# A change to a kernel

A Trainium2 kernel in raw Bass. Each change is traced through the code before it is run; then its result is given, and at the end why.

## The inputs

From the reference program:

~~~python
kernel_name = 'mk_conv_seq_d2_conv_nhwc512_r4_d6e3ec'
~~~

The reference program's inputs, by name, type and shape:

~~~text
x: float32 [8, 32, 32, 128]
L0_conv_ln_scale: float32 [128]
L0_conv_ln_bias: float32 [128]
L0_conv_w_qkv: float32 [128, 384]
L0_conv_b_qkv: float32 [384]
L0_conv_w_out: float32 [128, 128]
L0_conv_b_out: float32 [128]
L1_conv_Win: float32 [128, 128]
L1_conv_b_in: float32 [128]
L1_conv_Wq: float32 [128, 128]
L1_conv_Wk: float32 [128, 128]
L1_conv_Wv: float32 [128, 128]
L1_conv_g1: float32 [128]
L1_conv_be1: float32 [128]
L1_conv_g2: float32 [128]
L1_conv_be2: float32 [128]
L1_conv_Wf1: float32 [128, 256]
L1_conv_bf1: float32 [256]
L1_conv_Wf2: float32 [256, 128]
L1_conv_bf2: float32 [128]
L1_conv_Wout: float32 [128, 128]
L1_conv_bout: float32 [128]
~~~

## The kernel

This version passes the check below. Parts that the changes do not touch are left out, as marked.

~~~python
import concourse.bass as bass
from concourse import mybir
from contextlib import ExitStack
P = 128
IMAGES, SIDE, C = 8, 32, 128
T = SIDE * SIDE
TILES = T // P
HALF = 512
HEADS, HD = 8, 16
PAIRS = HEADS // 2
PARTS = 3
ROWS1 = PARTS * 2 * HD
MROW = PARTS * HD
STEPS = PAIRS * TILES
POOL = 4
GRID = SIDE // POOL
POS = GRID * GRID
TOPK = 16
FF = 2 * C
SCALE = HD ** -0.5
SAFE_SQUARES = 60 / SCALE * 2 / 1.02
LN0_EPS, LN1_EPS = 1e-6, 1e-3
RSQRT_MAGIC = float(0x5F3759DF)
AT_LN0, AT_XN, AT_Q, AT_K, AT_V, AT_TOKX = 2, (8, 10), (11, 12), (13, 14), (15, 16), (18, 19)
AT_BOUND, AT_FLAG = (20, 21, 24, 26), 27
AT_AT, AT_TOK, AT_T, AT_Q1, AT_PK, AT_SC, AT_RT, AT_RB = 2, 4, 7, 7, 9, (11, 12, 13, 14), 15, 16
AT_SEL, AT_S2, AT_E2, AT_PT, AT_TOK2, AT_TT2, AT_T2 = 17, 18, 18, 20, 21, 23, 27
AT_FF, AT_GELU, AT_OUT = (28, 29), 29, (30, 31)
WARM = {AT_TOK: 4, AT_T: 28, AT_PK: 8, AT_SC[0]: 36, AT_SEL: 8, AT_PT: 16, AT_T2: 22, AT_OUT[0]: 8}
WAKE = 24
BEFORE = 15
AFTER = 38
TURNS_0 = PAIRS - 1 + BEFORE
TURNS = PAIRS + BEFORE
KQ_TURN = 6 + sum(TILES * j + 1 <= AT_K[1] for j in range(1, PAIRS))
V_TURN = 8 + sum(TILES * j + 1 <= AT_V[1] for j in range(1, PAIRS))
BEFORE_STEPS = 21
AFTER_STEPS = 45
FIRST_STEPS = 17
def two_layers(nc, x, ln_scale, ln_bias, w_qkv, b_qkv, w_out, b_out, Win, b_in, Wq, Wk, Wv, g1, be1, g2, be2,
               Wf1, bf1, Wf2, bf2, Wout, bout, out):
    fp32, f32r, bf16, i32 = mybir.dt.float32, mybir.dt.float32r, mybir.dt.bfloat16, mybir.dt.int32
    ALU = mybir.AluOpType
    ACT = mybir.ActivationFunctionType
    AX = mybir.AxisListType
# ... lines 46 to 48 left out
    with ExitStack() as ctx:
        def sb(name, shape, dt=fp32):
            return ctx.enter_context(nc.sbuf_tensor(name, shape, dt))
        def sem(name):
            return ctx.enter_context(nc.semaphore(name))
# ... lines 54 to 64 left out
        tok_bias, out_bias = sb("tok_bias", [P, C]), sb("out_bias", [P, C])
        win_sum, all_ones = sb("win_sum", [P, C]), sb("all_ones", [P, P])
        ident = sb("ident", [P, P])
        head_mask = sb("head_mask", [P, HEADS])
        below = sb("below", [POS, POS])
        iota_i, iota_f = sb("iota_i", [POS, TOPK], i32), sb("iota_f", [POS, TOPK])
        ones_row, ones_col = sb("ones_row", [1, POS]), sb("ones_col", [P, 1])
        X, xn = sb("X", [P, TILES, C]), sb("xn", [P, TILES, C])
        xhT, xnT = sb("xhT", [P, T]), sb("xnT", [P, T])
        squares, head_mask_b = sb("squares", [P, 2, T], bf16), sb("head_mask_b", [P, HEADS], bf16)
        peak, above, flag = sb("peak", [HEADS, 8]), sb("above", [P, 1]), sb("flag", [1, 1], i32)
        st0, ln0 = sb("st0", [P, TILES, 6]), sb("ln0", [P, 8, TILES])
        tokx_new, tokx = sb("tokx_new", [P, TILES, C]), sb("tokx", [P, TILES, C])
        qh, ql, kh, kl = (sb(n, [P, T], f32r) for n in ("qh", "ql", "kh", "kl"))
        v_new = sb("v_new", [P, TILES, C])
        Qs = sb("Qs", [P, PAIRS, T], f32r)
        Ks = sb("Ks", [P, PAIRS, T], f32r)
# ... lines 82 to 105 left out
        S = ctx.enter_context(nc.psum_tensor("S", [P, 2, T], fp32))
        O = ctx.enter_context(nc.psum_tensor("O", [P, HALF], fp32))
        A = ctx.enter_context(nc.psum_tensor("A", [P, HALF], fp32))
        BC = [ctx.enter_context(nc.psum_tensor(f"BC{i}", [P, HALF], fp32)) for i in range(2)]
        qkv_in, fold_in, weights_in = sem("qkv_in"), sem("fold_in"), sem("weights_in")
        first_filled = sem("first_filled")
        first_act, first_dve = sem("first_act"), sem("first_dve")
        first_steps = sem("first_steps")
        consts = sem("consts")
        vsetup = sem("vsetup")
# ... lines 116 to 120 left out
        a_filled, a_drained = sem("a_filled"), sem("a_drained")
# ... lines 122 to 124 left out
        before_done = sem("before_done")
        att_done = sem("att_done")
        after_done = sem("after_done")
        squares_first, squares_ready = sem("squares_first"), sem("squares_ready")
# ... lines 129 to 138 left out
        out_done = sem("out_done")
        sp_passed, pool_passed, pe_passed, dve_passed = sem("sp_passed"), sem("pool_passed"), sem("pe_passed"), sem("dve_passed")
        STACK_DMAS = 2 * (2 * PARTS + 1)
        MAX_TILES = HEADS * TILES
        QKV_DMAS, FOLD_DMAS, WEIGHT_DMAS = 6, 8, 10 + PARTS
        STACK1_DMAS = PAIRS * PARTS
        FIRST_FLAG, FIRST_DVE = 11, 13
        FIRST = [A, O, BC[0], BC[1], S[:, 0, 0:HALF], S[:, 0, HALF:T], S[:, 1, 0:HALF], S[:, 1, HALF:T]]
        def next_turn(turns):
            turns[1] += 1
            return turns[0] + turns[1]
        def half(t, h):
            return t[:, h * HALF:(h + 1) * HALF]
        def tiles4(t, h):
            return t[:, 4 * h:4 * h + 4, :]
        def flat4(t, h):
            return tiles4(t, h).rearrange("p a c -> p (a c)")
        def wait_for_flag(eng, base):
            if isinstance(base, int) and base == 0:
                eng.wait_ge(first_dve, FIRST_FLAG)
            else:
                eng.wait_ge(a_drained, base)
        block = ctx.enter_context(nc.Block())
        @block.sync
        def _(sp):
            def load_x(n):
                if not (isinstance(n, int) and n == 0):
                    sp.wait_ge(xn_ready, n)
                src = x_v[n] if isinstance(n, int) else x_v[bass.ds(n, 1)].rearrange("o p t c -> (o p) t c")
                sp.dma_start(X[:, :, :], src).then_inc(x_in, 16)
# ... lines 169 to 186 left out
            def row_maximum(n):
                sp.wait_ge(mneg_ready, n + 1)
                for h in range(HEADS):
                    r = 64 * (h % 2) + MROW
                    sp.dma_start(Qs[r:r + 1, h // 2, :].rearrange("o (t q) -> o t q", t=TILES).bitcast(fp32),
                                 mneg[h * TILES:(h + 1) * TILES, :].bitcast(fp32)).then_inc(mrow_in, 16)
            def stack1(n):
                for part, q in enumerate((q1h, q1h, q1l)):
                    if part == 0:
                        for h in range(2):
                            sp.wait_ge(b_drained[h], n * (AFTER // 2) + 4)
                    if part == 2:
                        sp.wait_ge(q1l_ready, n + 1)
                    for j in range(PAIRS):
                        r = 2 * HD * j
                        sp.dma_start(Q1s[2 * HD * part:2 * HD * (part + 1), j, :].bitcast(fp32), q[r:r + 2 * HD, :].bitcast(fp32))\
                            .then_inc(q1_stacked, 16)
            def store(n):
                dst = out_v[n] if isinstance(n, int) else out_v[bass.ds(n, 1)].rearrange("o p t c -> (o p) t c")
                for h in range(2):
                    sp.wait_ge(b_drained[h], (n + 1) * (AFTER // 2))
                    sp.dma_start(dst[:, 4 * h:4 * h + 4, :], tiles4(Y, h)).then_inc(out_done, 16)
# ... lines 209 to 219 left out
            def key_ones(j):
                for a in range(2):
                    r = 64 * a + MROW
                    sp.dma_start(Ks[r:r + 1, j, :].bitcast(fp32), k_ones[:, :]).then_inc(stack_in[j], 16)
# ... lines 224 to 234 left out
            def image(n, base, first=False, last=False, load=True):
                wait_for_flag(sp, base)
                sp.sem_inc(sp_passed, 1)
                with sp.If(sp.value_load(flag[0:1, 0:1], min_val=0, max_val=HEADS) > 0):
                    row_maximum(n)
                with sp.Else():
                    sp.sem_inc(mrow_in, 16 * HEADS)
                k_turn = base + (0 if first else 1) + KQ_TURN
                if load and not last:
                    load_x(n + 2)
                if not first:
                    stack1(n - 1)
                if not last:
                    for j in range(PAIRS - 1):
                        stack(n + 1, j, a_drained, k_turn - 2, k_turn)
                if not first:
                    store(n - 1)
                if not last:
                    stack(n + 1, PAIRS - 1, a_drained, k_turn - 2, k_turn)
# ... lines 254 to 262 left out
        def _(pool):
            def wait(signal, value):
                pool.wait_ge(signal, value)
                pool.sem_inc(pool_passed, 1)
            def step(n, ins):
                ins.then_inc(consts, 1)
                pool.wait_ge(consts, n)
# ... lines 270 to 284 left out
            def normalise(dst, src, ln, ready, need, done):
                wait(ready, need)
                for t in range(TILES):
                    ins = pool.tensor_scalar(dst[:, t, :], src[:, t, :], ln[:, 0, t:t + 1], ln[:, 1, t:t + 1],
                                             ALU.subtract, ALU.mult)
                ins.then_inc(done, 1)
            def place_v(n, j, v_drained, turns):
                wait(v_drained, turns)
                if not (isinstance(n, int) and n == 0):
                    wait(pv_done, STEPS * (n - 1) + TILES * (j + 1))
                pool.tensor_copy(Va[:, :, 2 * j:2 * j + 2, 0:HD],
                                 v_new[:, :, 2 * HD * j:2 * HD * (j + 1)].rearrange("p t (h d) -> p t h d", h=2))\
                    .then_inc(va_ready, 1)
            def means_share(n):
                wait(fold_added, 3)
                wait(ln0_ready, n + 1)
                if not (isinstance(n, int) and n == 0):
                    wait(tokx_moved, n)
                for t in range(TILES):
                    ins = pool.tensor_scalar(tokx_new[:, t, :], win_sum[:, :], ln0[:, 0, t:t + 1], None, ALU.mult)
                ins.then_inc(means_ready, 1)
            def square(n, k_turn):
                wait(a_drained, k_turn)
                for i, part in enumerate((qh, kh)):
                    ins = pool.tensor_tensor(squares[:, i, :], part[:, :].bitcast(fp32), part[:, :].bitcast(fp32), ALU.mult)
                ins.then_inc(squares_ready, 1)
            def q1_rest(n):
                wait(b_drained[0], n * (AFTER // 2) + 4)
                wait(b_drained[1], n * (AFTER // 2) + 4)
                if not (isinstance(n, int) and n == 0):
                    wait(q1_stacked, 16 * STACK1_DMAS * n)
                pool.tensor_tensor(q1l[:, :], q1T[:, :], q1h[:, :].bitcast(fp32), ALU.subtract).then_inc(q1l_ready, 1)
# ... lines 317 to 319 left out
            def image(n, base, first=False, last=False):
                v_turn = base + (0 if first else 1) + V_TURN
                if not first:
                    place_v(n, PAIRS - 1, a_drained, base)
                    wait(b_drained[1], (n - 1) * (AFTER // 2) + 2)
                if first:
                    wait(first_dve, FIRST_DVE)
                else:
                    wait(a_drained, base)
                pool.tensor_tensor(tokx[:, :, :], tokx_new[:, :, :], tok_bias[:, :].unsqueeze(1).to_broadcast([P, TILES, C]),
                                   ALU.add).then_inc(tokx_moved, 1)
                if not last:
                    normalise(xn, X, ln0, ln0_ready, n + 2, xn_ready)
                if not first:
                    q1_rest(n - 1)
                if not last:
                    square(n + 1, v_turn - V_TURN + KQ_TURN)
                    means_share(n + 1)
                    place_v(n + 1, 0, a_drained, v_turn)
                    place_v(n + 1, 1, a_drained, v_turn)
                    place_v(n + 1, 2, a_drained, v_turn)
# ... lines 341 to 346 left out
        def _(pe):
            def b_turn(n, k):
                b, before = k % 2, n * (AFTER // 2) + k // 2
                if not (isinstance(before, int) and before == 0):
                    pe.wait_ge(b_drained[b], before)
                return BC[b], b_filled[b]
            def b_ready(n, k):
                pe.wait_ge(b_drained[k % 2], n * (AFTER // 2) + k // 2 + 1)
            def a_turn(turns):
                k = next_turn(turns)
                if not (isinstance(k, int) and k == 1):
                    pe.wait_ge(a_drained, k - 1)
            def before_tasks(n, turns, s):
                if s in AT_XN:
                    h = AT_XN.index(s)
                    pe.wait_ge(xn_ready, n + 1)
                    a_turn(turns)
                    for t in range(4):
                        mm = pe.transpose(A[:, t * P:(t + 1) * P], xn[:, 4 * h + t, :], ident[:, :])
                    mm.then_inc(a_filled, 1)
                if s in AT_Q + AT_K:
                    c, h = (0, AT_Q.index(s)) if s in AT_Q else (C, AT_K.index(s))
                    a_turn(turns)
                    pe.matmul(A[:, :], wqkv_s[:, c:c + C], half(xnT, h), start=True, stop=True).then_inc(a_filled, 1)
                if s in AT_V:
                    a_turn(turns)
                    by_token(A, a_filled, [(xnT, wqkv_s[:, 2 * C:3 * C])], AT_V.index(s))
                if s in AT_TOKX:
                    a_turn(turns)
                    by_token(A, a_filled, [(xhT, win_s[:, :])], AT_TOKX.index(s))
                if s in AT_BOUND:
                    i, h = divmod(AT_BOUND.index(s), 2)
                    pe.wait_ge(squares_ready, n)
                    a_turn(turns)
                    pe.matmul(A[0:HEADS, :], head_mask_b[:, :], squares[:, i, h * HALF:(h + 1) * HALF],
                              start=True, stop=True).then_inc(a_filled, 1)
                if s == AT_FLAG:
                    pe.wait_ge(before_done, n * BEFORE_STEPS)
                    a_turn(turns)
                    pe.matmul(A[0:1, 0:1], above[:, :], ones_col[:, :], start=True, stop=True).then_inc(a_filled, 1)
            def row_maxima(n):
                for j in range(PAIRS):
                    pe.wait_ge(stack_in[j], 32 + 16 * STACK_DMAS * (n + 1))
                if not (isinstance(n, int) and n == 0):
                    pe.wait_ge(probs_ready, 2 * STEPS * n)
                for t in range(TILES):
                    for h in range(HEADS):
                        k = t * HEADS + h
                        if not (isinstance(n, int) and n == 0 and k < 2):
                            pe.wait_ge(max_drained, MAX_TILES * n + k - 1)
                        r = 64 * (h % 2)
                        for c in range(2):
                            mm = pe.matmul(S[:, k % 2, c * HALF:(c + 1) * HALF],
                                           Qs[r:r + MROW, h // 2, t * P:(t + 1) * P],
                                           Ks[r:r + MROW, h // 2, c * HALF:(c + 1) * HALF], start=True, stop=True)
                        mm.then_inc(max_filled, 1)
                pe.wait_ge(max_drained, MAX_TILES * (n + 1))
                pe.sem_inc(pe_passed, 1)
                pe.transpose(S[0:MAX_TILES, 0, 0:P], mx[:, :], ident[:, :]).then_inc(max_turned, 1)
                pe.wait_ge(mneg_ready, n + 1)
                pe.wait_ge(mrow_in, 16 * HEADS * (n + 1))
            def scores(n, s, c):
                j, kb = s // TILES, s % TILES
                before = 2 * STEPS * n + 2 * s + c - 1
                if not (isinstance(before, int) and before <= 0):
                    pe.wait_ge(probs_ready, before)
                if kb == 0 and c == 0:
                    pe.wait_ge(stack_in[j], 32 + 16 * STACK_DMAS * (n + 1))
                for a in range(2):
                    head = slice(64 * a, 64 * a + MROW + 1)
                    mm = pe.matmul(S[:, c, a * HALF:(a + 1) * HALF], Ks[head, j, kb * P:(kb + 1) * P],
                                   Qs[head, j, c * HALF:(c + 1) * HALF], start=True, stop=True)
                mm.then_inc(scores_ready, 1)
            def weighted(n, s):
                j, kb = s // TILES, s % TILES
# ... lines 422 to 426 left out
                for a in range(2):
                    for c in range(2):
                        r = 32 * (2 * a + c)
                        mm = pe.matmul(O[r:r + 32, :], Va[:, kb, 2 * j + a, :], Pr[:, s % 2, c, a * HALF:(a + 1) * HALF],
                                       start=(kb == 0), stop=(kb == TILES - 1))
                mm.then_inc(pv_done, 1)
            def turn_o(n, j, turns):
                pe.wait_ge(o_copied, PAIRS * n + j + 1)
                a_turn(turns)
                for t in range(4):
                    mm = pe.transpose(A[:, t * P:(t + 1) * P], Ot[:, t * P:(t + 1) * P], ident[:, :])
                mm.then_inc(a_filled, 1)
            def turn4(bank, filled, src, h):
                for t in range(4):
                    mm = pe.transpose(bank[:, t * P:(t + 1) * P], src[:, 4 * h + t, :], ident[:, :])
                mm.then_inc(filled, 1)
            def by_token(bank, filled, pairs, h):
                for t in range(4):
                    c = (4 * h + t) * P
                    for i, (lhs, w) in enumerate(pairs):
                        mm = pe.matmul(bank[:, t * P:(t + 1) * P], lhs[:, c:c + P], w, start=(i == 0),
                                       stop=(i == len(pairs) - 1))
                mm.then_inc(filled, 1)
            def after_tasks(n, s, attn_turn):
# ... lines 451 to 524 left out
                if s in AT_FF:
                    f = AT_FF.index(s)
                    for h in range(2):
                        b_ready(n, 30 + h)
                        bank, filled = b_turn(n, 32 + 2 * f + h)
                        pe.matmul(bank[:, :], wf1_s[:, f * C:(f + 1) * C], half(tT, h), start=True, stop=True)\
                            .then_inc(filled, 1)
                if s == AT_GELU:
                    for h in range(2):
# ... lines 534 to 538 left out
                if s in AT_OUT:
                    h = AT_OUT.index(s)
                    for f in range(2):
                        pe.wait_ge(gelu_ready, 2 * n + 1 + f)
                        for t in range(4):
                            c = (4 * h + t) * P
                            mm = pe.matmul(BC[h][:, t * P:(t + 1) * P], hT[:, f, c:c + P], w2o[:, f, :],
                                           start=False, stop=(t == 3 and f == 1))
                    mm.then_inc(b_filled[h], 1)
            def by_token_first(bank, lhs, w, h):
                by_token(bank, first_filled, [(lhs, w)], h)
# ... lines 550 to 556 left out
            for i in range(4):
                if i < 2:
                    pe.wait_ge(first_act, 1 + i)
                pe.matmul(FIRST[4 + i], wqkv_s[:, i // 2 * C:(i // 2 + 1) * C], half(xnT, i % 2), start=True, stop=True)\
                    .then_inc(first_filled, 1)
            pe.wait_ge(fold_in, 16 * FOLD_DMAS)
            pe.transpose(BC[0][:, 0:P], wo_s[:, :], ident[:, :])
            pe.transpose(BC[0][:, P:2 * P], wf2_s[:, 0, :], ident[:, :])
            pe.transpose(BC[0][:, 2 * P:3 * P], wf2_s[:, 1, :], ident[:, :]).then_inc(folded, 1)
            for h in range(2):
                by_token_first(FIRST[h], xnT, wqkv_s[:, 2 * C:3 * C], h)
# ... lines 568 to 570 left out
            pe.matmul(BC[1][:, 2 * C:3 * C], wT[:, 2, :], wout_s[:, :], start=True, stop=True).then_inc(folded, 1)
            pe.matmul(BC[0][:, 0:C], vecB[:, 0, :], win_s[:, :], start=True, stop=True)
            pe.matmul(BC[0][:, C:2 * C], vecB[:, 1, :], wout_s[:, :], start=True, stop=True)
            pe.wait_ge(vsetup, 1)
            pe.matmul(BC[0][:, 2 * C:3 * C], all_ones[:, :], win_s[:, :], start=True, stop=True).then_inc(folded, 1)
            pe.wait_ge(vsetup, 2)
            for i in range(4):
                pe.wait_ge(squares_first, 1 + i // 2)
                pe.matmul(FIRST[4 + i][0:HEADS, :], head_mask_b[:, :], squares[:, i // 2, i % 2 * HALF:(i % 2 + 1) * HALF],
                          start=True, stop=True).then_inc(first_filled, 1)
            pe.wait_ge(first_dve, 10)
            pe.wait_ge(first_steps, FIRST_STEPS)
            pe.matmul(FIRST[4][0:1, 0:1], above[:, :], ones_col[:, :], start=True, stop=True).then_inc(first_filled, 1)
            pe.wait_ge(fold_added, 3)
            pe.wait_ge(fold_copied, 3)
            for h in range(2):
                by_token_first(BC[h], xhT, win_s[:, :], h)
            def image(n, base, first=False, last=False):
                wait_for_flag(pe, base)
                pe.sem_inc(pe_passed, 1)
                with pe.If(pe.value_load(flag[0:1, 0:1], min_val=0, max_val=HEADS) > 0):
                    row_maxima(n)
                with pe.Else():
                    pe.sem_inc(max_filled, MAX_TILES)
                    pe.sem_inc(max_turned, 1)
                turns = [base, 0]
                for s in range(STEPS):
                    scores(n, s, 0)
                    scores(n, s, 1)
                    if s > 0:
                        weighted(n, s - 1)
                    elif not first:
                        weighted(n - 1, STEPS - 1)
                    if s == 1 and not first:
                        turn_o(n - 1, PAIRS - 1, turns)
                    if s > 1 and s % TILES == 1:
                        turn_o(n, s // TILES - 1, turns)
                    if not last:
                        before_tasks(n + 1, turns, s)
                    if not first:
                        after_tasks(n - 1, s, base + 1)
            image(0, 0, first=True)
            pe.wait_ge(weights_in, 16 * WEIGHT_DMAS)
            pe.wait_ge(first_dve, FIRST_DVE)
            with pe.Fori(1, IMAGES - 1) as n:
                image(n, TURNS_0 + (n - 1) * TURNS)
# ... lines 617 to 627 left out
        def _(act):
            def drain_a(turns):
                k = next_turn(turns)
                act.wait_ge(a_filled, k)
            def drain_b(n, k):
                act.wait_ge(b_filled[k % 2], n * (AFTER // 2) + k // 2 + 1)
                return BC[k % 2], b_drained[k % 2]
            def exps(n, s, c):
                act.wait_ge(scores_ready, 2 * STEPS * n + 2 * s + c + 1)
                used = STEPS * n + s - 1
                if c == 0 and not (isinstance(used, int) and used <= 0):
                    act.wait_ge(pv_done, used)
                act.activation(Pr[:, s % 2, c, :], S[:, c, :], ACT.Exp, scale=SCALE).then_inc(probs_ready, 1)
            def before_tasks(n, turns, s):
                if s in AT_XN:
                    h = AT_XN.index(s)
                    drain_a(turns)
                    act.activation(half(xhT, h), A[:, :], ACT.Copy)
                    act.activation(half(xnT, h), A[:, :], ACT.Identity, bias=LNB, scale=LNS).then_inc(a_drained, 1)
                for _ in range((AT_Q + AT_K + AT_V + AT_TOKX + AT_BOUND + (AT_FLAG,)).count(s)):
                    next_turn(turns)
            def after_tasks(n, s):
                if s in (AT_T, AT_T2):
                    g, be, k0 = (G1, BE1, 4) if s == AT_T else (G2, BE2, 30)
                    for h in range(2):
                        bank, drained = drain_b(n, k0 + h)
                        act.activation(half(tT, h), bank[:, :], ACT.Identity, bias=be, scale=g).then_inc(drained, 1)
                if s == AT_Q1:
                    if not (isinstance(n, int) and n == 0):
                        act.wait_ge(q1_stacked, 16 * STACK1_DMAS * n)
                    for h in range(2):
                        bank, drained = drain_b(n, 6 + h)
                        act.activation(half(q1T, h), bank[:, :], ACT.Copy)
                        act.activation(half(q1h, h), bank[:, :], ACT.Copy).then_inc(drained, 1)
                if s in (AT_PT, AT_TT2):
                    dst, k0 = {AT_PT: (E2T, 24), AT_TT2: (tok2T, 28)}[s]
                    for h in range(2):
                        bank, drained = drain_b(n, k0 + h)
                        act.activation(half(dst, h), bank[:, :], ACT.Copy).then_inc(drained, 1)
                if s == AT_S2:
                    for h in range(2):
                        act.wait_ge(b_drained[h], n * (AFTER // 2) + 12)
                        g = slice(TILES * HEADS // 2 * h, TILES * HEADS // 2 * (h + 1))
                        act.activation(E2[:, g, :], E2[:, g, :], ACT.Exp, scale=SCALE).then_inc(e2_exp, 1)
                if s == AT_GELU:
                    for f in range(2):
                        for h in range(2):
                            act.wait_ge(b_drained[h], n * (AFTER // 2) + 17 + f)
                        act.activation(hT[:, f, :], hT[:, f, :], ACT.Gelu).then_inc(gelu_ready, 1)
            act.wait_ge(fold_in, 16 * FOLD_DMAS)
            act.wait_ge(consts, 2)
            act.activation(vecB[:, 0, :], ident[:, :], ACT.Identity, bias=BO, scale=0.0)
            act.activation(vecB[:, 1, :], ident[:, :], ACT.Identity, bias=BF2, scale=0.0).then_inc(fold_copied, 1)
            act.wait_ge(qkv_in, 16 * QKV_DMAS)
            for h in range(2):
                act.wait_ge(first_filled, 1 + h)
                act.activation(half(xnT, h), FIRST[6 + h][:, :], ACT.Identity, bias=LNB, scale=LNS)
                act.activation(half(xhT, h), FIRST[6 + h][:, :], ACT.Copy).then_inc(first_act, 1)
            for i in range(4):
                act.wait_ge(first_filled, 3 + i)
                act.activation(half(kh if i >= 2 else qh, i % 2), FIRST[4 + i][:, :], ACT.Identity, bias=BK if i >= 2 else BQ)\
                    .then_inc(first_hi, 1)
            act.wait_ge(folded, 1)
            act.activation(wT[:, :, :].rearrange("p a c -> p (a c)"), BC[0][:, 0:3 * P], ACT.Copy).then_inc(fold_copied, 1)
            for i, part in enumerate((qh, kh)):
# ... lines 693 to 696 left out
                act.wait_ge(first_hi, 2 + 2 * i)
                act.wait_ge(first_dve, 2 + 2 * i)
                act.activation(squares[:, i, :], part[:, :].bitcast(fp32), ACT.Square).then_inc(squares_first, 1)
            def image(n, base, first=False, last=False):
                turns = [base, 0]
                for s in range(STEPS):
                    exps(n, s, 0)
                    exps(n, s, 1)
                    if (s == 1 and not first) or (s > 1 and s % TILES == 1):
                        next_turn(turns)
                    if not last:
                        before_tasks(n + 1, turns, s)
                    if not first:
                        after_tasks(n - 1, s)
# ... lines 711 to 718 left out
        def _(dve):
            def step(own, ins):
                ins.then_inc(own[0], 1)
                own[2] += 1
                dve.wait_ge(own[0], own[1] + own[2])
            def drain_a(turns):
                dve.wait_ge(a_filled, next_turn(turns))
            def drain_b(n, k):
                dve.wait_ge(b_filled[k % 2], n * (AFTER // 2) + k // 2 + 1)
                return BC[k % 2], b_drained[k % 2]
# ... lines 729 to 753 left out
            def drain_tokx(bank, h):
                for i in range(4):
                    t = 4 * h + i
                    ins = dve.scalar_tensor_tensor(out=tokx_new[:, t, :], in0=bank[:, i * C:(i + 1) * C],
                                                   scalar=ln0[:, 6, t:t + 1], in1=tokx_new[:, t, :], op0=ALU.mult, op1=ALU.add)
                return ins
            def drain_qk(own, bank, is_k, h):
                hi, lo, bias = (kh, kl, BK) if is_k else (qh, ql, BQ)
                step(own, dve.tensor_scalar(half(hi, h), bank, bias, None, ALU.add))
                return dve.scalar_tensor_tensor(out=half(lo, h), in0=bank, scalar=bias, in1=half(hi, h).bitcast(fp32),
                                                op0=ALU.add, op1=ALU.subtract)
            def drain_v(bank, h):
                return dve.tensor_tensor(tiles4(v_new, h), bank[:, :].rearrange("p (t c) -> p t c", t=4),
                                         rows[:, 0:1, :].to_broadcast([P, 4, C]), ALU.add)
            def bound(own):
                step(own, dve.tensor_reduce(peak[:, 4:6], peak[:, 0:4].rearrange("h (i c) -> h i c", i=2), AX.X, ALU.max))
                step(own, dve.tensor_tensor(peak[:, 6:7], peak[:, 4:5], peak[:, 5:6], ALU.add))
                step(own, dve.tensor_scalar(above[0:HEADS, :], peak[:, 6:7], SAFE_SQUARES, None, ALU.is_gt))
            def before_tasks(n, turns, own, s):
                if s in AT_XN:
                    next_turn(turns)
                if s == AT_LN0:
                    dve.wait_ge(x_in, 16 * (n + 1))
                    layer_norm(own, X, st0, ln0, LN0_EPS, ln0_ready, deviation=True)
                if s in AT_Q + AT_K:
                    h = AT_Q.index(s) if s in AT_Q else AT_K.index(s)
                    if s == AT_Q[0]:
                        for j in range(PAIRS):
                            dve.wait_ge(stack_in[j], 32 + 16 * STACK_DMAS * n)
                    drain_a(turns)
                    drain_qk(own, A[:, :], s in AT_K, h).then_inc(a_drained, 1)
                if s in AT_V:
                    dve.wait_ge(va_ready, PAIRS * n)
                    drain_a(turns)
                    drain_v(A, AT_V.index(s)).then_inc(a_drained, 1)
                if s in AT_TOKX:
                    h = AT_TOKX.index(s)
                    dve.wait_ge(means_ready, n + 1)
                    drain_a(turns)
                    drain_tokx(A, h).then_inc(a_drained, 1)
                if s in AT_BOUND:
                    i = AT_BOUND.index(s)
                    drain_a(turns)
                    dve.tensor_reduce(peak[:, i:i + 1], A[0:HEADS, :], AX.X, ALU.max).then_inc(a_drained, 1)
                if s == AT_BOUND[3]:
                    dve.wait_ge(a_drained, turns[0] + turns[1])
                    bound(own)
                if s == AT_FLAG:
                    dve.wait_ge(mrow_in, 16 * HEADS * n)
                    drain_a(turns)
                    dve.tensor_copy(flag[:, :], A[0:1, 0:1]).then_inc(a_drained, 1)
            def row_maxima(n):
                for t in range(TILES):
                    for h in range(HEADS):
                        k = t * HEADS + h
                        dve.wait_ge(max_filled, MAX_TILES * n + k + 1)
                        dve.tensor_reduce(mx[:, h * TILES + t:h * TILES + t + 1], S[:, k % 2, :], AX.X, ALU.max)\
                            .then_inc(max_drained, 1)
                dve.wait_ge(max_turned, n + 1)
                dve.tensor_scalar(mneg[:, :], S[0:MAX_TILES, 0, 0:P], -1.0, None, ALU.mult).then_inc(mneg_ready, 1)
            def copy_o(n, j):
                dve.wait_ge(pv_done, STEPS * n + TILES * (j + 1))
                dve.tensor_copy(Ot[:, :], O[:, :]).then_inc(o_copied, 1)
            def divide_o(n, j, turns, own):
                drain_a(turns)
                o = A[:, :].rearrange("p (t a c e) -> p t a c e", t=4, a=2, c=2)
                r = rden[:, :].rearrange("p (t a c) -> p t a c", t=4, a=2)
                step(own, dve.reciprocal(rden[:, :].rearrange("p (u o) -> p u o", o=1),
                                        A[:, :].rearrange("p (u e) -> p u e", e=32)[:, :, HD:HD + 1]))
                for c in range(2):
                    ins = dve.tensor_tensor(
                        attn[:, 4 * c:4 * c + 4, 2 * HD * j:2 * HD * (j + 1)].rearrange("p t (a d) -> p t a d", a=2),
                        o[:, :, :, c, 0:HD], r[:, :, :, c:c + 1].to_broadcast([P, 4, 2, HD]), ALU.mult)
                ins.then_inc(a_drained, 1)
            def normal_form(own, src):
                layer_norm(own, src, st1, ln1, LN1_EPS, after_done)
                own[2] += 1
                dve.wait_ge(own[0], own[1] + own[2])
                for t in range(TILES):
                    ins = dve.tensor_scalar(that[:, t, :], src[:, t, :], ln1[:, 0, t:t + 1], ln1[:, 1, t:t + 1],
                                            ALU.subtract, ALU.mult)
                    if t % 4 == 3:
                        ins.then_inc(that_ready, 1)
            def after_tasks(n, own, s):
# ... lines 838 to 841 left out
                if s == AT_TOK:
                    dve.wait_ge(tokx_moved, n + 1)
                    for h in range(2):
                        bank, drained = drain_b(n, 2 + h)
                        dve.tensor_tensor(flat4(tok, h), bank[:, :], flat4(tokx, h), ALU.add).then_inc(drained, 1)
                        dve.wait_ge(drained, n * (AFTER // 2) + 2)
                    normal_form(own, tok)
                if s == AT_T:
                    for h in range(2):
                        dve.wait_ge(b_drained[h], n * (AFTER // 2) + 3)
                        fields = pooled[:, POS // 2 * h:POS // 2 * (h + 1)]
                        step(own, dve.tensor_reduce(fields.rearrange("p (y x) -> p y x", x=GRID),
                                                    half(tT, h).rearrange("p (y a x b) -> p y x a b", y=GRID // 2, a=POOL, x=GRID),
                                                    AX.XY, ALU.add))
                        dve.tensor_scalar(fields, fields, 1.0 / POOL ** 2, None, ALU.mult).then_inc(pooled_ready, 1)
                if s == AT_PK:
                    bank, drained = drain_b(n, 8)
                    keys = bank[0:ROWS1, 0:PAIRS * POS].rearrange("p (j k) -> p j k", j=PAIRS)
                    def place(rows1, part):
                        for a in range(2):
                            ins = dve.tensor_scalar(K1s[rows1, :, a, :], part[rows1, :, :].bitcast(fp32),
                                                    pair_mask[rows1, a:a + 1], None, ALU.mult)
                        return ins
# ... lines 865 to 887 left out
                if s == AT_RB:
                    bank, drained = drain_b(n, 19)
                    dve.tensor_copy(rB[:, :], bank[0:POS, 0:POS]).then_inc(drained, 1)
                    dve.wait_ge(drained, n * (AFTER // 2) + 10)
                    step(own, dve.tensor_tensor(rsel[:, :], rB[:, :], ident[0:POS, 0:POS], ALU.mult))
# ... lines 893 to 898 left out
                    dve.tensor_scalar(hot[:, :, :], iota_f[:, :].unsqueeze(1).to_broadcast([POS, HEADS, TOPK]),
                                      rank[:, 0:1], None, ALU.is_equal).then_inc(hot_ready, 1)
                if s == AT_SEL:
                    mask = head_mask[:, :].unsqueeze(2)
# ... lines 903 to 908 left out
                G = TILES * HEADS // 2
# ... lines 910 to 925 left out
                if s == AT_TOK2:
                    for h in range(2):
                        bank, drained = drain_b(n, 26 + h)
                        dve.tensor_tensor(flat4(tok2, h), bank[:, :], flat4(tok, h), ALU.add).then_inc(drained, 1)
                        dve.wait_ge(drained, n * (AFTER // 2) + 14)
                    normal_form(own, tok2)
# ... lines 932 to 937 left out
                if s in AT_OUT:
                    h = AT_OUT.index(s)
                    if h == 0 and not (isinstance(n, int) and n == 0):
                        dve.wait_ge(out_done, 2 * 16 * n)
                    bank, drained = drain_b(n, 36 + h)
                    dve.tensor_tensor(tiles4(Y, h), bank[:, :].rearrange("p (t c) -> p t c", t=4),
                                      out_bias[:, :].unsqueeze(1).to_broadcast([P, 4, C]), ALU.add).then_inc(drained, 1)
            dve.memset(all_ones[:, :], 1.0)
            dve.memset(ones_row[:, :], 1.0)
            dve.memset(ones_col[:, :], 1.0)
            dve.memset(above[:, :], 0.0)
            dve.memset(no_maximum, 0.0)
            dve.memset(k_ones[:, :], 1.0).then_inc(vsetup, 1)
            dve.wait_ge(consts, 11)
            dve.tensor_copy(head_mask_b[:, :], head_mask[:, :])
            dve.tensor_copy(iota_f[:, :], iota_i[:, :]).then_inc(vsetup, 1)
            own = [first_steps, 0, 0]
            dve.wait_ge(x_in, 16)
            layer_norm(own, X, st0, ln0, LN0_EPS, ln0_ready, deviation=True)
            dve.wait_ge(ln0_ready, 1)
            for t in range(TILES):
# ... lines 959 to 963 left out
            for i in range(4):
                hi, lo, bias = (kh, kl, BK) if i >= 2 else (qh, ql, BQ)
                dve.wait_ge(first_filled, 3 + i)
                dve.wait_ge(first_hi, 1 + i)
                dve.scalar_tensor_tensor(out=half(lo, i % 2), in0=FIRST[4 + i], scalar=bias, in1=half(hi, i % 2).bitcast(fp32),
                                         op0=ALU.add, op1=ALU.subtract).then_inc(first_dve, 1)
            for h in range(2):
                dve.wait_ge(first_filled, 7 + h)
                drain_v(FIRST[h], h).then_inc(first_dve, 1)
            dve.wait_ge(fold_in, 16 * FOLD_DMAS)
            dve.wait_ge(folded, 3)
            dve.tensor_tensor(tok_bias[:, :], BC[0][:, 0:C], rows[:, 1, :], ALU.add).then_inc(fold_added, 1)
            dve.tensor_tensor(out_bias[:, :], BC[0][:, C:2 * C], rows[:, 2, :], ALU.add).then_inc(fold_added, 1)
            dve.tensor_copy(win_sum[:, :], BC[0][:, 2 * C:3 * C]).then_inc(fold_added, 1)
            for i in range(4):
                dve.wait_ge(first_filled, 9 + i)
                dve.tensor_reduce(peak[:, i:i + 1], FIRST[4 + i][0:HEADS, :], AX.X, ALU.max).then_inc(first_dve, 1)
            dve.wait_ge(first_dve, 10)
            bound(own)
            assert own[2] == FIRST_STEPS
            dve.wait_ge(first_filled, 13)
            dve.tensor_copy(flag[:, :], FIRST[4][0:1, 0:1]).then_inc(first_dve, 1)
            dve.wait_ge(means_ready, 1)
            for h in range(2):
                dve.wait_ge(first_filled, 14 + h)
                drain_tokx(BC[h], h).then_inc(first_dve, 1)
            def image(n, base, first=False, last=False):
                wait_for_flag(dve, base)
                dve.sem_inc(dve_passed, 1)
                with dve.If(dve.value_load(flag[0:1, 0:1], min_val=0, max_val=HEADS) > 0):
                    row_maxima(n)
                with dve.Else():
                    dve.sem_inc(max_drained, MAX_TILES)
                    dve.sem_inc(mneg_ready, 1)
                turns = [base, 0]
                own_b = [before_done, n * BEFORE_STEPS, 0]
                own_a = [after_done, (n - 1) * AFTER_STEPS if not first else 0, 0]
                own_o = [att_done, n * PAIRS - (0 if first else 1), 0]
                for s in range(STEPS):
                    if s == 0 and not first:
                        copy_o(n - 1, PAIRS - 1)
                    if s > 0 and s % TILES == 0:
                        copy_o(n, s // TILES - 1)
                    if s == 1 and not first:
                        divide_o(n - 1, PAIRS - 1, turns, own_o)
                    if s > 1 and s % TILES == 1:
                        divide_o(n, s // TILES - 1, turns, own_o)
                    if not last:
                        before_tasks(n + 1, turns, own_b, s)
                    if not first:
                        after_tasks(n - 1, own_a, s)
                assert last or own_b[2] == BEFORE_STEPS
                assert first or own_a[2] == AFTER_STEPS
# ... lines 1017 to 1027 left out
_INS = ['x', 'L0_conv_ln_scale', 'L0_conv_ln_bias', 'L0_conv_w_qkv', 'L0_conv_b_qkv', 'L0_conv_w_out', 'L0_conv_b_out',
# ... lines 1029 to 1031 left out
_OUTS = [((8, 32, 32, 128), 'float32')]
def kernel(**inputs):
# ... lines 1034 to 1039 left out
    for name in _INS:
        a = _np.ascontiguousarray(inputs[name])
        arrays[f"in_{name}_dram"] = a
        args.append(nc.dram_tensor(f"in_{name}_dram", a.shape, _mybir.dt.from_np(a.dtype), kind="ExternalInput").ap())
    for i, (shape, dtype) in enumerate(_OUTS):
        dt = _mybir.dt.from_np(_np.dtype(dtype))
        args.append(nc.dram_tensor(f"out_{i}_dram", shape, dt, kind="ExternalOutput").ap())
# ... lines 1047 to 1051 left out
~~~

## The check

Each version is built for the chip and then run in the instruction-level simulator with its race detector on. The run must end, and the outputs must be finite and agree with the reference within bounds. A version can fail by a data race, a semaphore race, a deadlock, NaN or inf, wrong values, a read of memory that it has not written, or a refusal by the build. The simulator fills memory that was never written with NaN and refuses most reads of bytes that still belong to an earlier tile.

## Change 1, to the kernel above

~~~diff
--- before.py
+++ after.py
@@ -22,21 +22,21 @@
 LN0_EPS, LN1_EPS = 1e-6, 1e-3
 RSQRT_MAGIC = float(0x5F3759DF)
 AT_LN0, AT_XN, AT_Q, AT_K, AT_V, AT_TOKX = 2, (8, 10), (11, 12), (13, 14), (15, 16), (18, 19)
-AT_BOUND, AT_FLAG = (20, 21, 24, 26), 27
+AT_BOUND, AT_FLAG = 20, 22
 AT_AT, AT_TOK, AT_T, AT_Q1, AT_PK, AT_SC, AT_RT, AT_RB = 2, 4, 7, 7, 9, (11, 12, 13, 14), 15, 16
 AT_SEL, AT_S2, AT_E2, AT_PT, AT_TOK2, AT_TT2, AT_T2 = 17, 18, 18, 20, 21, 23, 27
 AT_FF, AT_GELU, AT_OUT = (28, 29), 29, (30, 31)
 WARM = {AT_TOK: 4, AT_T: 28, AT_PK: 8, AT_SC[0]: 36, AT_SEL: 8, AT_PT: 16, AT_T2: 22, AT_OUT[0]: 8}
 WAKE = 24
-BEFORE = 15
+BEFORE = 12
 AFTER = 38
 TURNS_0 = PAIRS - 1 + BEFORE
 TURNS = PAIRS + BEFORE
 KQ_TURN = 6 + sum(TILES * j + 1 <= AT_K[1] for j in range(1, PAIRS))
 V_TURN = 8 + sum(TILES * j + 1 <= AT_V[1] for j in range(1, PAIRS))
-BEFORE_STEPS = 21
+BEFORE_STEPS = 22
 AFTER_STEPS = 45
-FIRST_STEPS = 17
+FIRST_STEPS = 18
 def two_layers(nc, x, ln_scale, ln_bias, w_qkv, b_qkv, w_out, b_out, Win, b_in, Wq, Wk, Wv, g1, be1, g2, be2,
                Wf1, bf1, Wf2, bf2, Wout, bout, out):
     fp32, f32r, bf16, i32 = mybir.dt.float32, mybir.dt.float32r, mybir.dt.bfloat16, mybir.dt.int32
@@ -68,11 +68,11 @@
         head_mask = sb("head_mask", [P, HEADS])
         below = sb("below", [POS, POS])
         iota_i, iota_f = sb("iota_i", [POS, TOPK], i32), sb("iota_f", [POS, TOPK])
-        ones_row, ones_col = sb("ones_row", [1, POS]), sb("ones_col", [P, 1])
+        ones_row = sb("ones_row", [1, POS])
         X, xn = sb("X", [P, TILES, C]), sb("xn", [P, TILES, C])
         xhT, xnT = sb("xhT", [P, T]), sb("xnT", [P, T])
-        squares, head_mask_b = sb("squares", [P, 2, T], bf16), sb("head_mask_b", [P, HEADS], bf16)
-        peak, above, flag = sb("peak", [HEADS, 8]), sb("above", [P, 1]), sb("flag", [1, 1], i32)
+        squares, head_mask_b = sb("squares", [P, 2, T], bf16), sb("head_mask_b", [P, 32], bf16)
+        peak, prow, flag = sb("peak", [P, 1]), sb("prow", [1, 256]), sb("flag", [1, 1], i32)
         st0, ln0 = sb("st0", [P, TILES, 6]), sb("ln0", [P, 8, TILES])
         tokx_new, tokx = sb("tokx_new", [P, TILES, C]), sb("tokx", [P, TILES, C])
         qh, ql, kh, kl = (sb(n, [P, T], f32r) for n in ("qh", "ql", "kh", "kl"))
@@ -142,7 +142,7 @@
         MAX_TILES = HEADS * TILES
         QKV_DMAS, FOLD_DMAS, WEIGHT_DMAS = 6, 8, 10 + PARTS
         STACK1_DMAS = PAIRS * PARTS
-        FIRST_FLAG, FIRST_DVE = 11, 13
+        FIRST_FLAG, FIRST_DVE = 8, 10
         FIRST = [A, O, BC[0], BC[1], S[:, 0, 0:HALF], S[:, 0, HALF:T], S[:, 1, 0:HALF], S[:, 1, HALF:T]]
         def next_turn(turns):
             turns[1] += 1
@@ -356,6 +356,13 @@
                 k = next_turn(turns)
                 if not (isinstance(k, int) and k == 1):
                     pe.wait_ge(a_drained, k - 1)
+            def sums_of_squares(bank, filled):
+                for i in range(2):
+                    for h in range(2):
+                        r = 32 * (2 * i + h)
+                        mm = pe.matmul(bank[r:r + 32, :], head_mask_b[:, :], squares[:, i, h * HALF:(h + 1) * HALF],
+                                       start=True, stop=True)
+                mm.then_inc(filled, 1)
             def before_tasks(n, turns, s):
                 if s in AT_XN:
                     h = AT_XN.index(s)
@@ -374,16 +381,13 @@
                 if s in AT_TOKX:
                     a_turn(turns)
                     by_token(A, a_filled, [(xhT, win_s[:, :])], AT_TOKX.index(s))
-                if s in AT_BOUND:
-                    i, h = divmod(AT_BOUND.index(s), 2)
+                if s == AT_BOUND:
                     pe.wait_ge(squares_ready, n)
                     a_turn(turns)
-                    pe.matmul(A[0:HEADS, :], head_mask_b[:, :], squares[:, i, h * HALF:(h + 1) * HALF],
-                              start=True, stop=True).then_inc(a_filled, 1)
+                    sums_of_squares(A, a_filled)
                 if s == AT_FLAG:
-                    pe.wait_ge(before_done, n * BEFORE_STEPS)
                     a_turn(turns)
-                    pe.matmul(A[0:1, 0:1], above[:, :], ones_col[:, :], start=True, stop=True).then_inc(a_filled, 1)
+                    pe.transpose(A[0:1, 0:P], peak[:, :], ident[:, :]).then_inc(a_filled, 1)
             def row_maxima(n):
                 for j in range(PAIRS):
                     pe.wait_ge(stack_in[j], 32 + 16 * STACK_DMAS * (n + 1))
@@ -574,13 +578,10 @@
             pe.wait_ge(vsetup, 1)
             pe.matmul(BC[0][:, 2 * C:3 * C], all_ones[:, :], win_s[:, :], start=True, stop=True).then_inc(folded, 1)
             pe.wait_ge(vsetup, 2)
-            for i in range(4):
-                pe.wait_ge(squares_first, 1 + i // 2)
-                pe.matmul(FIRST[4 + i][0:HEADS, :], head_mask_b[:, :], squares[:, i // 2, i % 2 * HALF:(i % 2 + 1) * HALF],
-                          start=True, stop=True).then_inc(first_filled, 1)
-            pe.wait_ge(first_dve, 10)
-            pe.wait_ge(first_steps, FIRST_STEPS)
-            pe.matmul(FIRST[4][0:1, 0:1], above[:, :], ones_col[:, :], start=True, stop=True).then_inc(first_filled, 1)
+            pe.wait_ge(squares_first, 2)
+            sums_of_squares(FIRST[4], first_filled)
+            pe.wait_ge(first_dve, 7)
+            pe.transpose(FIRST[5][0:1, 0:P], peak[:, :], ident[:, :]).then_inc(first_filled, 1)
             pe.wait_ge(fold_added, 3)
             pe.wait_ge(fold_copied, 3)
             for h in range(2):
@@ -644,7 +645,7 @@
                     drain_a(turns)
                     act.activation(half(xhT, h), A[:, :], ACT.Copy)
                     act.activation(half(xnT, h), A[:, :], ACT.Identity, bias=LNB, scale=LNS).then_inc(a_drained, 1)
-                for _ in range((AT_Q + AT_K + AT_V + AT_TOKX + AT_BOUND + (AT_FLAG,)).count(s)):
+                for _ in range((AT_Q + AT_K + AT_V + AT_TOKX + (AT_BOUND, AT_FLAG)).count(s)):
                     next_turn(turns)
             def after_tasks(n, s):
                 if s in (AT_T, AT_T2):
@@ -765,10 +766,14 @@
             def drain_v(bank, h):
                 return dve.tensor_tensor(tiles4(v_new, h), bank[:, :].rearrange("p (t c) -> p t c", t=4),
                                          rows[:, 0:1, :].to_broadcast([P, 4, C]), ALU.add)
-            def bound(own):
-                step(own, dve.tensor_reduce(peak[:, 4:6], peak[:, 0:4].rearrange("h (i c) -> h i c", i=2), AX.X, ALU.max))
-                step(own, dve.tensor_tensor(peak[:, 6:7], peak[:, 4:5], peak[:, 5:6], ALU.add))
-                step(own, dve.tensor_scalar(above[0:HEADS, :], peak[:, 6:7], SAFE_SQUARES, None, ALU.is_gt))
+            def bound(own, row):
+                both = prow[:, 0:P].rearrange("o (i h e) -> o i h e", i=2, h=2)
+                larger = prow[:, P:P + 64].rearrange("o (i e) -> o i e", i=2)
+                step(own, dve.tensor_copy(prow[:, 0:P], row))
+                step(own, dve.tensor_tensor(larger, both[:, :, 0, :], both[:, :, 1, :], ALU.max))
+                step(own, dve.tensor_tensor(prow[:, 192:224], prow[:, P:P + 32], prow[:, P + 32:P + 64], ALU.add))
+                step(own, dve.tensor_reduce(prow[:, 224:225], prow[:, 192:224], AX.X, ALU.max))
+                return dve.tensor_scalar(flag[:, :], prow[:, 224:225], SAFE_SQUARES, None, ALU.is_gt)
             def before_tasks(n, turns, own, s):
                 if s in AT_XN:
                     next_turn(turns)
@@ -791,17 +796,13 @@
                     dve.wait_ge(means_ready, n + 1)
                     drain_a(turns)
                     drain_tokx(A, h).then_inc(a_drained, 1)
-                if s in AT_BOUND:
-                    i = AT_BOUND.index(s)
+                if s == AT_BOUND:
                     drain_a(turns)
-                    dve.tensor_reduce(peak[:, i:i + 1], A[0:HEADS, :], AX.X, ALU.max).then_inc(a_drained, 1)
-                if s == AT_BOUND[3]:
-                    dve.wait_ge(a_drained, turns[0] + turns[1])
-                    bound(own)
+                    dve.tensor_reduce(peak[:, :], A[:, :], AX.X, ALU.max).then_inc(a_drained, 1)
                 if s == AT_FLAG:
                     dve.wait_ge(mrow_in, 16 * HEADS * n)
                     drain_a(turns)
-                    dve.tensor_copy(flag[:, :], A[0:1, 0:1]).then_inc(a_drained, 1)
+                    bound(own, A[0:1, 0:P]).then_inc(a_drained, 1)
             def row_maxima(n):
                 for t in range(TILES):
                     for h in range(HEADS):
@@ -944,12 +945,12 @@
                                       out_bias[:, :].unsqueeze(1).to_broadcast([P, 4, C]), ALU.add).then_inc(drained, 1)
             dve.memset(all_ones[:, :], 1.0)
             dve.memset(ones_row[:, :], 1.0)
-            dve.memset(ones_col[:, :], 1.0)
-            dve.memset(above[:, :], 0.0)
+            dve.memset(head_mask_b[:, :], 0.0)
             dve.memset(no_maximum, 0.0)
             dve.memset(k_ones[:, :], 1.0).then_inc(vsetup, 1)
             dve.wait_ge(consts, 11)
-            dve.tensor_copy(head_mask_b[:, :], head_mask[:, :])
+            dve.wait_ge(vsetup, 1)
+            dve.tensor_copy(head_mask_b[:, 0:HEADS], head_mask[:, :])
             dve.tensor_copy(iota_f[:, :], iota_i[:, :]).then_inc(vsetup, 1)
             own = [first_steps, 0, 0]
             dve.wait_ge(x_in, 16)
@@ -975,17 +976,14 @@
             dve.tensor_tensor(tok_bias[:, :], BC[0][:, 0:C], rows[:, 1, :], ALU.add).then_inc(fold_added, 1)
             dve.tensor_tensor(out_bias[:, :], BC[0][:, C:2 * C], rows[:, 2, :], ALU.add).then_inc(fold_added, 1)
             dve.tensor_copy(win_sum[:, :], BC[0][:, 2 * C:3 * C]).then_inc(fold_added, 1)
-            for i in range(4):
-                dve.wait_ge(first_filled, 9 + i)
-                dve.tensor_reduce(peak[:, i:i + 1], FIRST[4 + i][0:HEADS, :], AX.X, ALU.max).then_inc(first_dve, 1)
-            dve.wait_ge(first_dve, 10)
-            bound(own)
+            dve.wait_ge(first_filled, 9)
+            dve.tensor_reduce(peak[:, :], FIRST[4], AX.X, ALU.max).then_inc(first_dve, 1)
+            dve.wait_ge(first_filled, 10)
+            bound(own, FIRST[5][0:1, 0:P]).then_inc(first_dve, 1)
             assert own[2] == FIRST_STEPS
-            dve.wait_ge(first_filled, 13)
-            dve.tensor_copy(flag[:, :], FIRST[4][0:1, 0:1]).then_inc(first_dve, 1)
             dve.wait_ge(means_ready, 1)
             for h in range(2):
-                dve.wait_ge(first_filled, 14 + h)
+                dve.wait_ge(first_filled, 11 + h)
                 drain_tokx(BC[h], h).then_inc(first_dve, 1)
             def image(n, base, first=False, last=False):
                 wait_for_flag(dve, base)
~~~

### Trace

1. The hunks, in order.
- Constants: `AT_BOUND, AT_FLAG = 20, 22`, `BEFORE` 15 to 12, `BEFORE_STEPS` 21 to 22, `FIRST_STEPS` 17 to 18.
- SBUF: `ones_col` and `above` go, `head_mask_b` becomes [P, 32], `peak` becomes [P, 1], `prow` [1, 256] is new.
- `FIRST_FLAG, FIRST_DVE = 8, 10`.
- PE: new `sums_of_squares`, four matmuls into one bank at partitions 0, 32, 64, 96.
- PE `before_tasks`: one bound turn, then a transpose of `peak` into `A[0:1, 0:P]`; the wait on `before_done` goes.
- PE prologue: the same on `FIRST[4]` and `FIRST[5]`; the wait on `first_steps` goes.
- ACT: the list of skipped turns.
- DVE: new `bound`, one `tensor_reduce` into `peak`, `flag` written by `bound`.
- DVE set-up: memset of `head_mask_b`, a wait on `vsetup`, copy into columns 0:8.
- DVE prologue: `first_filled` thresholds 9, 10, 11+h.

2. Turn count. XN, Q, K, V and TOKX take 2 each, bound 1, flag 1, so 12 = `BEFORE`. Image 0 adds `turn_o` at s = 9, 17, 25: 15 = `TURNS_0`. A middle image adds one more at s = 1: 16 = `TURNS`. ACT's tuple with `(AT_BOUND, AT_FLAG)` skips 10 and drains the 2 XN turns. DVE counts XN through `next_turn` and drains the rest. In all three, the `turn_o` part of a step comes before `before_tasks`. The counts agree.

3. Moved order. The flag at s = 22 now precedes the `turn_o` of s = 25. Next image waits `a_drained` at `base`, which needs every turn, the flag's among them. `KQ_TURN` and `V_TURN` count `turn_o` at or below s = 14 and 16, which do not move.

4. Step counts. Old prologue: 17 less 3 for `bound` leaves 14 for `layer_norm`; with 4 steps now, 18. Old image: 14, plus 4 `drain_qk` steps, plus 3 = 21; now 22. Both asserts hold.

5. Prologue semaphores. `first_dve` gets 4 from the lo parts, 2 from v, 1 from `peak` (7), 1 from `flag` (8), 2 from tokx (10). PE's `pe.wait_ge(first_dve, 7)` is met exactly by the reduce. `first_filled`: 2 + 4 + 2 = 8, sums 9, transpose 10, tokx 11 and 12. DVE's waits 9, 10, 11+h match.

6. Could PE overwrite `FIRST[4]` or `FIRST[5]` while q is still being drained? PE waits `squares_first` 2. ACT's square for i = 1 waits `first_hi` 4 and `first_dve` 4, so all four banks have been read by both engines. `FIRST[5]` is a different bank from `FIRST[4]`, so the transpose meets no reader. Image 0's scores write `S` only after `first_dve` 8, which follows `bound`'s copy of the row.

7. Bank shape. Each matmul takes 128 rows, 32 stationary columns and 512 bf16 moving columns, output 32 partitions by one 2 KiB bank. `weighted` writes `O[r:r + 32, :]` at the same four offsets. Does a later `start=True` harm an earlier result? The Trainium skill says that flag clears bits, not data, only in the bank and quadrants written; the four quadrants are distinct. Together they write all 128 partitions, so the reduce reads no unwritten row. One increment on the last matmul suffices, since the Trainium skill says matmuls complete in program order.

8. `head_mask_b`. Columns 8:32 must be written: the memset covers them. The copy to 0:8 on the same engine follows `dve.wait_ge(vsetup, 1)`; that increment is on a later memset of the strict FIFO engine. PE reads after `vsetup` 2, posted by the `iota_f` copy behind the mask copy. The zero columns yield zero rows in the bank.

9. Is `peak` ready for PE at s = 22 without `before_done`? `a_turn` waits `a_drained` at k - 1. Between s = 20 and s = 22 no `turn_o` falls (25 is next), so k - 1 is the bound turn, whose drain is the reduce itself. Image 0: bound is turn 13, flag 14, wait 13. Next write of `peak` follows the next bound's `a_filled`, which PE posts after its transpose. Closed both ways.

10. The transpose: `peak` [128, 1] gives one partition by 128 columns, fp32, with the [P, P] `ident`. The existing `mx` transpose has 64 columns and the same form. Every `peak` row is finite, so the transposed row stays finite.

11. `bound` arithmetic. Row index is 32(2i + h) + e, and `both` splits 0:128 as i, h, e with strides 64, 32, 1: correct. `larger` is 128:192, the max over h. 192:224 is q plus k. 224 is the max over e; entries e = 8..31 are 0, below any nonnegative sum. The old flag counted heads above `SAFE_SQUARES`; the new one is 1 when any is, and every reader tests `> 0`. The range 0..8 holds 0 and 1. The i32 output takes 1.0 or 0.0.

12. Hazards inside `bound`. Each of four instructions passes through `step`, whose wait follows it, so the Trainium skill's warning on same-engine reads is met. The last reads 224 after that wait. Only the first instruction reads PSUM, one input. Rewriting `prow` an image later follows DVE's own wait on `a_drained` at `base` or `first_dve` 8.

13. `flag` overwritten at s = 22 rather than 27: can SP or PE still be reading? DVE waits `mrow_in` at 16 * `HEADS` * n, reached only after SP's branch of the current image; the flag's `a_filled` comes from PE after its own load.

14. Deadlock. At s = 20 PE needs `squares_ready`; Pool issues `square` before `means_share`, which DVE needs already at s = 18. `square` waits on the K turns of s = 14. Between bound and flag, DVE runs TOK2 at s = 21, fed by PE's s = 21, ahead of PE's flag. PE's s = 25 turn needs the flag drain, which needs only `mrow_in` and PE's s = 22. No cycle. For the next image's `squares`, Pool waits for later `a_drained` turns, so PE's reads are finished.

15. Removed names: printed uses of `ones_col` and `above` are all in the diff. Left-out lines in `after_tasks` and `layer_norm` are not changed by the diff, so they leave the counts above as they are. SBUF growth is near 1 KiB per partition; the total cannot be formed.

16. Nothing found fails. The riskiest new access is PE's read of `peak` without the step wait, closed by `pe.wait_ge(a_drained, k - 1)` in images and `pe.wait_ge(first_dve, 7)` in the prologue. The forecast is a pass.

Verdict before the run: it passes the check (chance of passing: 90 in 100).

### Result

The version passed the check.

## Why change 1 passed

A near version failed with a data race:

~~~text
RaceCondition: Single-core race (core 0)
WRITE(head_mask_b) without proper synchronization with prior op WRITE(head_mask_b) which is DVE instruction #3, but this WRITE is only synchronized with DVE instructions through #0.
Prior Instruction I-6122 : DVE Memset out=[dt.uint32@head_mask_b_set:[[16, 128], [1, 16]]] mode=Const constant=0 
Current Instruction I-6126 : DVE TensorCopy wait:S[consts]>=11 out=[dt.bfloat16@head_mask_b_set:[[32, 128], [1, 8]]] in=[dt.float32@head_mask_set:[[8, 128], [1, 8]]] 
~~~

From that version to this one:

~~~diff
--- before.py
+++ after.py
@@ -950,4 +950,5 @@
             dve.memset(k_ones[:, :], 1.0).then_inc(vsetup, 1)
             dve.wait_ge(consts, 11)
+            dve.wait_ge(vsetup, 1)
             dve.tensor_copy(head_mask_b[:, 0:HEADS], head_mask[:, :])
             dve.tensor_copy(iota_f[:, :], iota_i[:, :]).then_inc(vsetup, 1)
~~~

The place where the near version broke is the second write of `head_mask_b`. Before the change, `dve.tensor_copy(head_mask_b[:, :], head_mask[:, :])` was its only printed writer. The change widens it to 32 columns, zeroes it by memset and copies into `head_mask_b[:, 0:HEADS]`, so two DVE writes overlap.

`dve.wait_ge(vsetup, 1)` orders them. The increment sits on the `k_ones` memset, issued after the `head_mask_b` memset on the same in-order engine, so the wait covers both. PE reads `head_mask_b` only after `vsetup` 2, posted by the `iota_f` copy after the mask copy.

The near version differs by that line alone. Its message names the pair: I-6122 clears 16 uint32 a row (32 bf16), I-6126 writes the first 8 bf16 with only `S[consts]>=11`. That wait covers no DVE write, hence "only synchronized with DVE instructions through #0". The deciding rule: an overlapping write on DVE needs a wait or an explicit drain; the message shows that program order is not enough.

The Trainium skill measures stale same-engine reads without a semaphore and finds that one intervening DVE op removes them. It measures no write after write. Here two memsets stand between, so harm on a chip is unclear and not run.

The trace in hindsight. The forecast was right. Step 8 decided it: it quotes the wait and places the increment on a later DVE memset, which is what the near run shows to be needed.

Recounted: 12 turns a set, 15 and 16 per image, steps 18 and 22, `first_dve` 7, 8 and 10, `first_filled` 9 to 12, bound and flag as turns 13 and 14 of image 0.

Step 14's words on TOK2 at s = 21 rest partly on left-out `after_tasks` lines. The pass settles, in the build and the simulator, the doubts on deadlock there, on the unsummed space of step 15, and on the `peak` read that step 16 ranked riskiest.

To carry over. When a change pads a buffer by zeroing it and then overwriting part of it on the same engine, look between the two writes for an explicit drain, or for a wait on a semaphore raised by the memset itself or by a later compute instruction of that engine, since the race detector does not accept DVE program order between the two writes.
